# A change to a kernel

A Trainium2 kernel in raw Bass. Each change is traced through the code before it is run; then its result is given, and at the end why.

## The inputs

From the reference program:

~~~python
kernel_name = 'mk_seq_postln_d2_jaxref_r8_61a16f'
~~~

The reference program's inputs, by name, type and shape:

~~~text
L0_attn_hidden_states: float32 [4, 1024, 128]
L0_attn_Wq: float32 [128, 128]
L0_attn_Wk: float32 [128, 128]
L0_attn_Wv: float32 [128, 128]
L0_attn_conv_q: float32 [128, 4]
L0_attn_conv_k: float32 [128, 4]
L0_attn_conv_v: float32 [128, 4]
L0_attn_Wb: float32 [4, 128]
L0_attn_Wmix: float32 [4, 128]
L0_attn_norm_w: float32 [32]
L0_attn_Wo: float32 [128, 128]
L0_ffn_router_w: float32 [8, 128]
L0_ffn_w1: float32 [8, 256, 128]
L0_ffn_w2: float32 [8, 128, 256]
L1_attn_a_param: float32 [128]
L1_attn_w_in: float32 [8, 16, 16]
L1_attn_w_a: float32 [8, 16, 16]
L1_ffn_w1_w: float32 [512, 128]
L1_ffn_w1_s: float32 [512]
L1_ffn_w2_w: float32 [512, 128]
L1_ffn_w2_s: float32 [512]
L1_ffn_h1_w: float32 [512, 512]
L1_ffn_h1_s: float32 [512]
L1_ffn_h2_w: float32 [512, 512]
L1_ffn_h2_s: float32 [512]
L1_ffn_w3_w: float32 [128, 512]
L1_ffn_w3_s: float32 [128]
~~~

## The kernel

This version passes the check below. Parts that the changes do not touch are left out, as marked.

~~~python
from contextlib import ExitStack
import numpy as np
import concourse.bass as bass
import concourse.mybir as mybir
from concourse.alu_op_type import AluOpType as ALU
F32 = mybir.dt.float32
F32R = mybir.dt.float32r
U32 = mybir.dt.uint32
ACT = mybir.ActivationFunctionType
AX = mybir.AxisListType
B, L, D = 4, 1024, 128
NH, DK, C = 4, 32, 32
TOK = 128
NT = L // TOK
W = B * TOK
CN = TOK // C
CT = B * CN
NC = NT * CT
TAPS = 4
HALO = TAPS - 1
E, HID = 8, 256
# ... lines 22 to 26 left out
WM = 2 * E * HID
# ... lines 28 to 39 left out
def build(nc, io):
    ctx = ExitStack()
    with ctx:
# ... lines 43 to 82 left out
        gb = sb("gb", [128, 2, W]); yg = sb("yg", [128, 2, W]); hf = sb("hf", [128, 2, W])
# ... lines 84 to 105 left out
        fbl = sb("fbl", [128, FC, W], F32R); fbh = sb("fbh", [128, FC, W], F32R)
        wmh = sb("wmh", [128, WM], F32R); wml = sb("wml", [128, WM], F32R)
# ... lines 108 to 123 left out
        bank = [ps(f"bank{i}") for i in range(8)]
# ... lines 125 to 132 left out
        btanh = [a5[:, :], yg[:, 0, :]]
        btran = [oT[:, :], yg[:, 1, :]]
        kspread = [[spread[:, :, :, :], texp[:, :, :, :, :].rearrange("p s b h c -> p (s b) h c")],
                   [gb[:, :, :].rearrange("p s (g h c) -> p (s g) h c", h=NH, c=C),
# ... lines 137 to 152 left out
        def high_of(p):
            return part_of(p, wmh, wfh)
        def low_of(p):
            return part_of(p, wml, wfl)
        names = """w_in cst_in conv_in x_in pk_half pk_stored pk_loaded tb_in fw_in ws_in0 ws_in1 ws_hi ws_lo xs_in tt_stored
# ... lines 158 to 161 left out
            inv_in tinit t_diag t_mul t_step t_turned s_zero x_zero sp_step
            texp_ready turn_done turn_ready in_done x_f x_ready os_done s_ready o_copied
            mixl_done mix_act mix_o o_ready osq_done oss_done ors_done og_done wo_done x1_hi
            r_done lg_ready tk1 tk2 tk3 tk4 tk5 th_done tk6 tk7 gate_ready gtp_done gt_ready gt_stored
            gb_in0 gb_in1 up_done gelu_done hi1 lo0 lo1 dn_done yg_ready acc_ready
            lru_proj lru_t lru_a lru_m lru_l lru_mult lru_gx lru_b lru_scan hst_ready x3_hi x3_ready
            g_done u_done g_act glu_f glu_hi fa_ready h1_done h1_act h1_hi fb_ready h2_done h2_act h2_hi f2_ready f2_last
            w3_done out_stored""".split()
        S = {n: sem(n) for n in names}
        for n in "1234":
            for k in ("d", "sq", "var", "rs", "x"):
                S[k + n] = sem(f"ln{n}_{k}")
        S["y3"], S["mu3"] = sem("ln3_y"), sem("ln3_mu")
        START = """turn_done turn_ready x_ready os_done s_ready o_copied x1 d2
            dn_done hi1 lo0 lo1 gelu_done yg_ready acc_ready w3_done gt_ready rs3 d3 lg_ready mix_act
            hst_ready out_stored fa_ready h1_done h2_done fb_ready x4 o_ready rs4 d4 x3_ready
            g_act glu_f""".split()
        CREDIT = {n: 1 for n in START}
        def after(name, n):
            return S[name], n + CREDIT.get(name, 0)
        gate_rows_out = nc.dram_tensor("gt", (NT * E, W), F32, kind="Internal").ap()
        block = ctx.enter_context(nc.Block())
        V, A, P, G = nc.vector, nc.scalar, nc.tensor, nc.gpsimd
        def rep(ap, axis, n):
            shape = list(ap.shape)
            shape[axis] = n
            return ap.broadcast_to(shape)
        def heads(n):
            return rep(cst[:, C_HEAD:C_HEAD + 128].rearrange("p (o h c) -> p o h c", o=1, h=NH), 1, n)
        def f32(ap):
            return ap.bitcast(F32)
        def by_seq(ap):
            return ap.rearrange("p (b n) -> p b n", b=B)
        LN_EXP, LN, SILU = "natural_log_exp_and_others", "natural_log", "silu_and_others"
        def by_chunk(ap):
            return ap.rearrange("p (c i) -> p c i", c=CT)
        def need(eng, name, n):
            if n > 0:
                eng.wait_ge(S[name], n)
        def slot(t):
            return 1 if t % 2 == 0 or t >= LEAD else 0
        def x_slot(t):
            return 1 if t % 2 == 0 and t < LEAD else 0
        def low_slot(e):
            return (e % 2) * HC
        def high_slot(e):
            return ((e + 1) % 2) * HC
        def project_bank(t, m):
            return m if t < LEAD else 0 if (t, m) == (LEAD + 1, 2) else 4 + m
        def beta_bank(t):
            return 3 if t < LEAD else 1 if t == LEAD + 1 else 7
        def gate_bank(c):
# ... lines 214 to 219 stand in the diff
            return range(0, 16) if half == 0 else range(16, C - 1)
        def pack_slot(t):
            return 0 if t == 0 else 1 if t in (1, 3) else 2
        def schedule(eng, ramps, dense, tails, drain):
            ramps[0](0, LEAD)
            ramps[1](0, LEAD + 1)
            dense(0, 1, None)
            ramps[2](0, 1, LEAD + 2)
            dense(1, 2, None, 1)
            tails(0, 1, 2, None, 2)
            dense(2, 3, 0, 3)
            tails(1, 2, 3, 0, 4)
            dense(3, 4, 1, 5)
            with eng.Fori(3, NT - 2) as t:
                tails(t - 1, t, t + 1, t - 2)
                dense(t + 1, t + 2, t - 1)
            tails(NT - 3, NT - 2, NT - 1, NT - 4)
            dense(NT - 1, None, NT - 3)
            tails(NT - 2, NT - 1, None, NT - 3)
            drain(NT - 2, NT - 1)
        @block.sync
        def _(sp):
            def load_x(t):
                sp.dma_start(xt[:, :, :], io["xh"][:, bass.ds(t * B, B), :]).then_inc(S["x_in"], 16)
            def load_tb(t):
                sp.dma_start(tb[:, :, :, :].rearrange("p b n c -> p (b n) c"),
                             io["tt"][:, bass.ds(t * CT, CT), :]).then_inc(S["tb_in"], 16)
            def load_tile(t):
                sp.wait_ge(*after("o_ready", t))
                sp.dma_start(pk[:, :, 1:, :], io["pack"][:, bass.ds(t * CT, CT), :, :]).then_inc(S["pk_loaded"], 16)
                load_tb(t)
                sp.wait_ge(S["wo_done"], t)
                load_x(t)
            def store_out(t):
                sp.wait_ge(*after("x4", t + 1))
                sp.dma_start(io["out"][:, bass.ds(t * W, W)], f1[:, :]).then_inc(S["out_stored"], 16)
            def load_xs(t):
                need(sp, "beta_proj", t)
                need(sp, "xt_ready", t)
                sp.dma_start(xs[:, :, :], io["xh"][:, t * B:(t + 1) * B, :]).then_inc(S["xs_in"], 16)
            def load_piece(p):
                need(sp, "ws_lo", max([q + 1 for q in range(p) if PIECE_BUF[q] == PIECE_BUF[p]], default=0))
                if p == 1:
                    sp.wait_ge(S["wtap_f"], 1)
                sp.dma_start(buf_of(p)[:, :], part_of(p, io["wm"], io["wf"])).then_inc(S[f"ws_in{PIECE_BUF[p]}"], 16)
            def store_pack(t):
                c0 = 0
                need(sp, "kt_done", t + 1)
                need(sp, "qkv_act", 3 * t + 3)
                if t > LEAD:
                    need(sp, "gram_read", 2 * t + 1)
# ... lines 271 to 278 left out
            def store_tt(p):
                need(sp, "t_turned", p + 1)
                need(sp, "tt_stored", 16 * p)
                sp.dma_start(io["tt"][:, 2 * p * CT:2 * (p + 1) * CT, :], ttps[p // 3][:, :, :]).then_inc(S["tt_stored"], 16)
# ... lines 283 to 325 left out
            def load_gate(m, e, f):
# ... lines 327 to 334 left out
                if e > 1:
                    sp.wait_ge(*after("yg_ready", E * m + e - 1))
                sp.dma_start(gb[:, e % 2, :], gate_rows_out[bass.ds(m * E + e, 1), :].broadcast_to([128, W]))                    .then_inc(S[f"gb_in{e % 2}"], 16)
            def dense(m, a, f, inv=0):
                if m is not None:
                    for e in range(E):
                        load_gate(m, e, f)
                        if isinstance(m, int) and m == 0 and e in (1, 4):
                            load_piece(PIECES[NT - 1][1 if e == 1 else 2])
# ... lines 344 to 348 left out
            def tails(f, m, a, l, inv=0):
                if a is not None and (not isinstance(a, int) or a < NT - 1):
                    if isinstance(a, int) and a == 3:
# ... lines 352 to 363 left out
            sp.wait_ge(*after("out_stored", 16 * (NT + 1)))
        @block.tensor
        def _(pe):
            def mm(out, lhsT, rhs, start=True, stop=True, skip=False):
                return P.matmul(out, lhsT, rhs, start=start, stop=stop, skip_group_check=skip)
            def mm3(out, wh, wl, xh, xl, start=True, stop=True):
                mm(out, wh, xl, start=start, stop=False)
                mm(out, wl, xh, start=False, stop=False)
                return mm(out, wh, xh, start=False, stop=stop)
            def flat(ap):
                return ap.rearrange("p h c -> p (h c)")
            def beta(t):
# ... lines 376 to 380 left out
                mm(by_seq(bank[beta_bank(t)][:, :]), wsm[:, 0, :], xs[:, :, HALO:HALO + TOK]).then_inc(S["beta_proj"], 1)
            def project(t, m):
# ... lines 383 to 385 left out
                elif m < 2:
                    need(pe, "rs_ln", 2 * (t - 1) + m + 1)
                    if t == NT - 1:
                        pe.wait_ge(*after("gelu_done", 3 * E))
                        pe.wait_ge(*after("hi1", E))
                elif t != LEAD + 1:
                    need(pe, "gram_read", 2 * (t - 1) + 1)
                    if t == NT - 1:
                        pe.wait_ge(*after("yg_ready", E))
                o = project_bank(t, m)
                xh, xl = xsh[x_slot(t)], xsl[x_slot(t)]
                for k in range(TAPS):
                    i = mm3(by_seq(bank[o][:, :]), wtaph[:, m, k, :], wtapl[:, m, k, :],
                            xh[:, :, k:k + TOK], xl[:, :, k:k + TOK], start=k == 0, stop=k == TAPS - 1)
                i.then_inc(S["qkv_proj"], 1)
            def squares(t):
                for m in range(2):
                    pe.wait_ge(S["sq_done"], 2 * t + m + 1)
                    need(pe, "rs_ln", 2 * (t - 1) + m + 1)
                    mm(bank[4 + m][:, :], head_w, squ[slot(t)][m]).then_inc(S["ss_done"], 1)
            def gram(t, g):
                pe.wait_ge(S["kq_done"], 2 * t + 2)
                if t == NT - 1 and g:
# ... lines 409 to 414 left out
                for c in range(8):
                    i = mm(bank[6 + g][:, c * 64:(c + 1) * 64], flat(kspread[slot(t)][g][:, c, :, :]),
# ... lines 417 to 424 left out
            mm(bank[6][:, 0:D], vec[:, V_S3:V_S3 + 1].broadcast_to([128, 128]), ident).then_inc(S["s3_row"], 1)
# ... lines 426 to 433 left out
                        project(t + 1, 2)
                else:
                    project(t + 1, 0)
                gram(t, 0)
                gram(t, 1)
                if t == 1:
                    project(t + 1, 1)
                    project(t + 1, 2)
            pe.wait_ge(S["s_zero"], 1)
            pe.wait_ge(S["fw_in"], 32)
            pe.wait_ge(S["qkv_act"], 3 * LEAD)
            pe.wait_ge(S["bt_ready"], LEAD)
            def mean_product(n, t, src, bk):
                pe.wait_ge(S["y" + n], t + 1)
                mm(bank[bk][:, :], mean_w, src[:, :]).then_inc(S["mu" + n], 1)
            def var_product(n, t, src, bk):
                pe.wait_ge(S["sq" + n], t + 1)
                mm(bank[bk][:, :], mean_w, src[:, :]).then_inc(S["var" + n], 1)
            def delta_turn(t, n):
                pe.wait_ge(S["texp_ready"], CN * t + n + 1)
                pe.wait_ge(S["pk_loaded"], 16 * t)
                pe.wait_ge(*after("turn_ready", CN * t + n))
                for b in range(B):
                    i = mm(bank[0][:, b * 64:(b + 1) * 64], flat(texp[:, n % 2, b, :, :]),
                           flat(pk[:, b * CN + n, SKT:SATT + 1, :]))
                i.then_inc(S["turn_done"], 1)
            def delta_in(t, n):
                k = CN * t + n
                pe.wait_ge(S["pk_loaded"], 16 * t)
                pe.wait_ge(*after("s_ready", k))
                pe.wait_ge(*after("o_copied", k))
                for b in range(B):
                    i = mm(bank[2][:, b * 96:(b + 1) * 96], flat(sexp[:, b, :, :]),
                           flat(pk[:, b * CN + n, SI:SQ + 1, :]), start=b == 0, stop=False, skip=True)
                i.then_inc(S["in_done"], 1)
            def delta_state(t, n):
                k = CN * t + n
                pe.wait_ge(*after("turn_ready", k + 1))
                pe.wait_ge(*after("x_ready", k + 1))
                for b in range(B):
                    o = bank[2][:, b * 96:(b + 1) * 96].rearrange("p (s c) -> p s c", s=3)[:, 0:3:2, :]
                    i = mm(o, flat(xexp[:, b, :, :]), gs[:, b, :, :], start=False, stop=b == B - 1, skip=True)
                i.then_inc(S["os_done"], 1)
            def up(t, e):
                pe.wait_ge(*after("x1", t + 1))
                for c in range(HC):
                    pe.wait_ge(*after("gelu_done", 3 * (E * t + e) - 1 + c if e else 3 * E * t))
                    if c:
                        pe.wait_ge(*after("hi1", E * t + e))
                    o = O_UP + e * HID + c * 128
                    mm3(bank[4 + c][:, :], wmh[:, o:o + 128], wml[:, o:o + 128], x1h[:, :], x1l[:, :])\
# ... lines 485 to 503 stand in the diff
                pe.wait_ge(S["x_in"], 16 * a + 16)
                mm(by_seq(bank[3][:, :]), wsm[:, 1, :], xv).then_inc(S["mixl_done"], 1)
            def head_sums(a):
                pe.wait_ge(S["osq_done"], a + 1)
                pe.wait_ge(*after("o_copied", CN * a + CN))
                mm(bank[2][:, :], head_w, a2[:, :]).then_inc(S["oss_done"], 1)
            def attention_out(a):
                pe.wait_ge(S["og_done"], a + 1)
                mm(by_seq(bank[3][:, :]), centre_w[:, :], xv, stop=False)
                mm(bank[3][:, :], wsm[:, 2, :], a3[:, :], start=False).then_inc(S["wo_done"], 1)
            def attention_var(a):
                pe.wait_ge(S["ors_done"], 2 * a + 2)
                var_product("1", a, a2, 2)
            def lru_gates(m):
                pe.wait_ge(S["x2"], m + 1)
                mm(bank[0][:, :], wsm[:, 3, :], x2[:, :]).then_inc(S["lru_proj"], 1)
                mm(bank[1][:, :], wsm[:, 4, :], x2[:, :]).then_inc(S["lru_proj"], 1)
            def router(a):
                pe.wait_ge(S["x1_hi"], 2 * a + 1)
                for b in range(B):
                    i = mm(bank[2][:, b * E:(b + 1) * E], x1[:, b * TOK:(b + 1) * TOK], wr[:, :])
                i.then_inc(S["r_done"], 1)
            def gate_turn(a):
                pe.wait_ge(S["gate_ready"], a + 1)
                for b in range(B):
                    i = mm(bank[3][0:E, b * TOK:(b + 1) * TOK], gate[:, b, :], ident)
                i.then_inc(S["gtp_done"], 1)
            def ramp1(a, s):
                pe.wait_ge(S["x_zero"], 1)
                project(s, 1)
                delta_in(a, 0)
                beta(s)
                delta_turn(a, 0)
                project(s, 2)
                delta_state(a, 0)
                delta_turn(a, 1)
                squares(s)
                delta_in(a, 1)
                project(s + 1, 0)
                delta_state(a, 1)
                delta_turn(a, 2)
                mix_gate(a)
                delta_in(a, 2)
                gram(s, 0)
                delta_state(a, 2)
                delta_turn(a, 3)
                gram(s, 1)
                delta_in(a, 3)
                beta(s + 1)
                delta_state(a, 3)
                project(s + 1, 1)
# ... lines 555 to 561 left out
                attention_var(a)
                gram(s, 0)
                router(a)
                pe.wait_ge(S["ws_lo"], WM // PIECE)
                pe.wait_ge(S["rs_ln"], 2 * (s + 1))
                up(a, 0)
                gate_turn(a)
                gram(s, 1)
            def ramp3(m, a, s):
                project(s, 0)
                head_sums(a)
                var_product("2", m, m2, 1)
                project(s, 1)
                attention_out(a)
                lru_gates(m)
                squares(s)
                attention_var(a)
                project(s, 2)
                router(a)
                beta(s)
                pe.wait_ge(S["lru_t"], 2 * m + 2)
                mean_product("3", m, m1, 0)
                pe.wait_ge(S["ws_lo"], WM // PIECE)
                pe.wait_ge(S["rs_ln"], 2 * (s + 1))
                up(a, 0)
                gate_turn(a)
                gram(s, 0)
                gram(s, 1)
                var_product("3", m, m2, 1)
                pe.wait_ge(*after("d3", m + 1))
                pe.wait_ge(*after("rs3", 2 * m + 1))
            def dense(m, a, f, inv=0):
                if a is not None:
                    pe.wait_ge(*after("lg_ready", a))
                    if isinstance(m, int) and m == 0:
                        pe.wait_ge(S["qkv_act"], 3 * (LEAD + 2))
                        pe.wait_ge(S["bt_ready"], LEAD + 2)
                    delta_turn(a, 0)
                if isinstance(m, int) and m in (0, 1):
                    pe.wait_ge(S["ws_lo"], WM // PIECE)
                    pe.wait_ge(S["rs_ln"], 2 * (LEAD + 2 + m))
                for e in range(E):
                    if m is not None:
                        if not isinstance(m, int) or m > 1 or e:
                            up(m, e)
                        if isinstance(m, int) and m in (0, 1) and e == 0:
                            pe.wait_ge(S["gram_read"], 2 * (LEAD + 2 + m))
                    if e == 0 and f is not None:
                        output_product(f)
                    if a is not None:
                        (delta_state if e % 2 else delta_in)(a, e // 2)
# ... lines 613 to 619 stand in the diff
                        delta_turn(a, e // 2 + 1)
                    if f is not None and e == E - 1:
                        if a is not None:
                            pe.wait_ge(*after("mix_act", a + 1))
                        var_product("4", f, f2, 3)
                if m is not None:
                    down(m, E - 1)
            def output_product(f):
                for c in range(FC):
                    pe.wait_ge(S["f2_ready"], FC * f + c + 1)
                    w = O_W3 + c * 128
                    i = mm3(bank[6][:, :], wfh[:, w:w + 128], wfl[:, w:w + 128], fah[:, c, :], fal[:, c, :],
                            start=c == 0, stop=c == FC - 1)
                i.then_inc(S["w3_done"], 1)
# ... lines 634 to 639 stand in the diff
                if c == 1:
                    pe.wait_ge(*after("d4", f if not isinstance(f, int) or f < NT - 1 else f - 1))
                    pe.wait_ge(*after("yg_ready", E * (f + 2 if not isinstance(f, int) or f < NT - 2 else NT)))
                mm3(bank[up_bank(c)][:, :], wfh[:, u:u + 128], wfl[:, u:u + 128], x3h[:, :], x3l[:, :])\
                    .then_inc(S["u_done"], 1)
            def hidden(f, o, base, xh, xl, ready, done, chunks=range(FC)):
                for c, p in [(c, p) for c in chunks for p in (o, o + 1)]:
                    if o == 0 and p == 0:
                        pe.wait_ge(*after(ready, FC * f + c + 1))
                    if base == O_H2 and c == 0:
                        pe.wait_ge(S["h1_act"], FC * f + p + 1)
                    w = base + c * FF + p * 128
                    i = mm3(bank[4 + p][:, :], wfh[:, w:w + 128], wfl[:, w:w + 128], xh[:, c, :], xl[:, c, :],
                            start=c == 0, stop=c == FC - 1)
                    if c == FC - 1:
                        i.then_inc(S[done], 1)
            def tails(f, m, a, l, inv=0):
                if f is not None:
                    last = f + 2 if m is not None else NT
                    if isinstance(f, int) and f == 0:
                        pe.wait_ge(S["ws_lo"], NPIECE)
                    pe.wait_ge(*after("x3_ready", f + 1))
                    pe.wait_ge(*after("gelu_done", 3 * E * last))
                    pe.wait_ge(*after("hi1", E * last))
                    glu(f, 0)
                if f is not None:
                    glu(f, 1)
                if a is not None:
                    head_sums(a)
                if f is not None:
                    glu(f, 2)
                if m is not None:
                    var_product("2", m, m2, 1)
                if f is not None:
                    glu(f, 3)
                    pe.wait_ge(*after("g_act", FC * f + FC - 1))
                    pe.wait_ge(*after("glu_f", FC * f + FC - 1))
                    hidden(f, 0, O_H1, fah, fal, "fa_ready", "h1_done")
                    pe.wait_ge(*after("glu_f", FC * f + FC))
                if a is not None:
                    if l is not None:
                        pe.wait_ge(*after("rs4", 2 * l + 1))
                    attention_out(a)
                if m is not None:
                    lru_gates(m)
                if f is not None:
                    hidden(f, 2, O_H1, fah, fal, "fa_ready", "h1_done", range(2))
                if a is not None:
                    attention_var(a)
                if f is not None:
                    hidden(f, 2, O_H1, fah, fal, "fa_ready", "h1_done", range(2, FC))
                if f is not None:
                    hidden(f, 0, O_H2, fbh, fbl, "fb_ready", "h2_done", range(2))
# ... lines 693 to 697 left out
                if f is not None:
                    hidden(f, 0, O_H2, fbh, fbl, "fb_ready", "h2_done", range(2, FC))
                if m is not None:
                    var_product("3", m, m2, 1)
                if f is not None:
                    hidden(f, 2, O_H2, fbh, fbl, "fb_ready", "h2_done")
                if a is not None:
                    gate_turn(a)
                leaving = isinstance(f, int) and f == NT - 2
# ... lines 707 to 711 left out
            def drain(l, f):
                def output_part(t, c, low_first=True):
                    w = O_W3 + c * 128
                    wh, wl, xh, xl = wfh[:, w:w + 128], wfl[:, w:w + 128], fah[:, c, :], fal[:, c, :]
                    if low_first:
                        pe.wait_ge(S["f2_ready"], FC * t + c + 1)
                        return mm3(bank[2][:, :], wh, wl, xh, xl, start=c == 0, stop=c == FC - 1)
                    pe.wait_ge(S["h2_hi"], FC * t + c + 1)
                    mm(bank[2][:, :], wl, xh, start=False, stop=False)
                    mm(bank[2][:, :], wh, xh, start=False, stop=False)
                    pe.wait_ge(S["f2_last"], 1)
                    return mm(bank[2][:, :], wh, xl, start=False, stop=True)
# ... lines 724 to 740 left out
                hidden(f, 0, O_H2, fbh, fbl, "fb_ready", "h2_done")
                for p in (2, 3):
                    pe.wait_ge(S["h1_act"], FC * f + p + 1)
                    for c in range(FC):
                        w = O_H2 + c * FF + p * 128
                        i = mm3(bank[4 + p][:, :], wfh[:, w:w + 128], wfl[:, w:w + 128], fbh[:, c, :], fbl[:, c, :],
# ... lines 747 to 752 left out
                for g in range(2):
                    c = slice(g * W // 2, (g + 1) * W // 2)
                    pe.wait_ge(S["sq4"], f + 1 + g)
                    mm(bank[3 - 3 * g][:, 0:W // 2], mean_w, f2[:, c]).then_inc(S["var4"], 1)
            schedule(pe, (ramp1, ramp2, ramp3), dense, tails, drain)
        @block.scalar
        def _(act):
# ... lines 760 to 763 left out
            def heads_in(t, m):
                s, p = slot(t), last_in(slot, t)
                act.wait_ge(S["qkv_proj"], 3 * t + m + 1)
                bk = bank[project_bank(t, m)]
                if t == NT - 1 and m == 0:
                    act.wait_ge(*after("dn_done", E))
                    act.wait_ge(*after("yg_ready", E))
                if m < 2:
                    need(act, "kq_done", 2 * p + 2)
                    need(act, "gram_done", 2 * p + 2)
                    A.activation(kq[s][m], bk[:, :], ACT.Silu).then_inc(S["qkv_act"], 1)
                    act.wait_ge(S["qkv_act"], 3 * t + m + 1)
                    A.activation(squ[s][m], kq[s][m], ACT.Square).then_inc(S["sq_done"], 1)
                else:
                    need(act, "pk_stored", 16 * last_in(pack_slot, t))
                    A.activation(pks[t][:, :, SV, :], by_chunk(bk[:, :]), ACT.Silu).then_inc(S["qkv_act"], 1)
            def beta_in(t):
                act.wait_ge(S["beta_proj"], t + 1)
                need(act, "beta_tmp", last_in(slot, t) + 1)
                if t == NT - 1:
# ... lines 784 to 826 left out
            def rstd_ln(n, t, bk, dst):
                act.wait_ge(S["var" + n], t + 1)
                A.activation(dst[:, :], bank[bk][:, :], ACT.Ln, bias=eps).then_inc(S["rs" + n], 1)
# ... lines 830 to 854 left out
            def lru_decay(m):
                if isinstance(m, int) and m == 0:
# ... lines 857 to 932 left out
            def dense(m, a, f, inv=0):
                for e in range(E):
                    if m is not None:
# ... lines 936 to 945 left out
                        if e == 0 and isinstance(m, int) and m in (0, 1):
                            act.wait_ge(S["gram_done"], 2 * (LEAD + 2 + m))
                        if e == 1 and isinstance(m, int) and m in (0, 1):
                            act.wait_ge(S["pk_stored"], 16 * (LEAD + 1 + m))
                        A.activation(fbh[:, s, :], bank[4][:, :], ACT.Gelu).then_inc(S["gelu_done"], 1)
# ... lines 951 to 955 left out
                        A.activation(fbh[:, s + 1, :], bank[5][:, :], ACT.Gelu).then_inc(S["hi1"], 1)
# ... lines 957 to 965 left out
            def silu(f, c):
                act.wait_ge(S["g_done"], FC * f + c + 1)
                act.wait_ge(*after("glu_f", FC * f + max(c - 1, 0)))
                A.activation(gb[:, c % 2, :], bank[gate_bank(c)][:, :], ACT.Silu,
# ... lines 970 to 985 left out
            def tails(f, m, a, l, inv=0):
                F_, M_, A_, L_ = f is not None, m is not None, a is not None, l is not None
                if F_:
                    A.preload_act_table_set(SILU)
                    act.wait_ge(*after("yg_ready", E * (f + 2 if M_ else NT) - 1))
# ... lines 991 to 993 left out
                if F_:
                    act.wait_ge(*after("yg_ready", E * (f + 2 if M_ else NT)))
# ... lines 996 to 1071 left out
        def _(pool):
# ... lines 1073 to 1075 left out
            def solve(p, rows):
                apm, tpm = apms[p], tpms[p // 3]
                for j in rows:
# ... lines 1079 to 1086 left out
                    G.tensor_tensor(m, a, r, ALU.mult).then_inc(S["t_mul"], 1)
# ... lines 1088 to 1090 left out
            def solve_init(p):
                tpm = tpms[p // 3]
                if p == 3:
                    pool.wait_ge(S["ws_lo"], NPIECE)
                    pool.wait_ge(S["qkv_proj"], 3 * NT)
# ... lines 1096 to 1100 left out
            def t_spread(a, n):
                if isinstance(a, int) and a == 0:
# ... lines 1103 to 1109 left out
                G.tensor_tensor(texp[:, n % 2, :, :, :], rep(src[:, :, n:n + 1, :], 2, NH), heads(B), ALU.mult)\
# ... lines 1111 to 1130 left out
            def dense(m, a, f, inv=0):
                for e in range(E):
                    if m is not None:
                        k = E * m + e
                        pool.wait_ge(*after("hi1", k + 1))
                        if e == 0 and isinstance(m, int) and m in (0, 1):
                            pool.wait_ge(S["pk_half"], 16 * (m + 1))
                        sh, sl = high_slot(e) + 1, low_slot(e) + 1
                        G.tensor_tensor(fbl[:, sl, :], hf[:, 1, :], f32(fbh[:, sh, :]), ALU.subtract)\
                            .then_inc(S["lo1"], 1)
                        if e:
                            pool.wait_ge(*after("yg_ready", k))
# ... lines 1143 to 1146 left out
                            G.tensor_tensor(acc[:, :], (x1 if e == 1 else acc)[:, :], yg[:, (e - 1) % 2, :], ALU.add)\
# ... lines 1148 to 1152 left out
                    if isinstance(m, int) and m == 0 and e < E - 1:
# ... lines 1154 to 1160 left out
            def tails(f, m, a, l, inv=0):
                if f is not None:
# ... lines 1163 to 1170 left out
                    for o in range(FC):
# ... lines 1172 to 1176 left out
                        G.tensor_tensor(fbl[:, o, :], hf[:, o % 2, :], f32(fbh[:, o, :]), ALU.subtract)\
                            .then_inc(S["fb_ready"], 1)
                if a is not None and (not isinstance(a, int) or a < NT - 1):
# ... lines 1180 to 1186 left out
            def drain(l, f):
# ... lines 1188 to 1191 left out
                for o in range(FC):
                    pool.wait_ge(S["h1_hi"], FC * f + o + 1)
                    G.tensor_tensor(fbl[:, o, :], hf[:, o % 2, :], f32(fbh[:, o, :]), ALU.subtract)\
# ... lines 1195 to 1201 left out
        def _(dve):
            tt, ts, stt = V.tensor_tensor, V.tensor_scalar, V.scalar_tensor_tensor
            dve.wait_ge(S["conv_in"], 32)
            tt(wtap[:, :, :, :], rep(wqkv[:, :, :].rearrange("p m (o n) -> p m o n", o=1), 2, TAPS),
               conv[:, :, :, :], ALU.mult).then_inc(S["wtap_f"], 1)
            dve.wait_ge(S["wtap_hi"], 1)
            tt(wtapl[:, :, :, :], wtap[:, :, :, :], f32(wtaph[:, :, :, :]), ALU.subtract).then_inc(S["wtap_done"], 1)
            def split_x(t):
# ... lines 1210 to 1214 left out
                tt(xsl[x][:, :, :], xs[:, :, :], f32(xsh[x][:, :, :]), ALU.subtract).then_inc(S["xt_ready"], 1)
            def unit_rows(t):
# ... lines 1217 to 1219 left out
                for m in range(2):
                    dve.wait_ge(S["rs_act"], 2 * t + m + 1)
                    tt(pack[:, :, SK + m, :], by_chunk(kq[s][m]), by_chunk(squ[s][m]), ALU.mult).then_inc(S["kq_done"], 1)
                dve.wait_ge(S["kq_done"], 2 * t + 1)
                V.transpose(pack[:, :, SKT, :], pack[:, :, SK, :]).then_inc(S["kt_done"], 1)
            def beta_rows(t):
# ... lines 1226 to 1229 left out
                ts(beta_tok[:, t * CT:(t + 1) * CT], btran[s][:, 0:W:C], 0.5, 0.5, ALU.mult, ALU.add)\
                    .then_inc(S["beta_tok_done"], 1)
            def gram_rows(t, g):
                pack = pks[t]
                bk = bank[6 + g][:, :].rearrange("p (c s i) -> p c s i", c=8, s=2)
# ... lines 1235 to 1238 left out
                tt(pack[:, g * 8:(g + 1) * 8, SATT, :], bk[:, :, 1, :],
                   rep(causal.rearrange("p (o i) -> p o i", o=1), 1, 8), ALU.mult)
                tt(kkp[:, c0:c0 + 8, :], bk[:, :, 0, :],
                   rep(beta_tok[:, t * CT + g * 8:t * CT + g * 8 + 8].rearrange("p (c o) -> p c o", o=1), 2, C),
                   ALU.mult).then_inc(S["gram_read"], 1)
# ... lines 1244 to 1261 left out
            def centre_rows(w, total, name, count):
                V.tensor_reduce(total, w, AX.X, ALU.add).then_inc(S[name + "_sum"], 1)
                dve.wait_ge(S[name + "_sum"], count)
                ts(total, total, -1.0 / D, None, ALU.mult).then_inc(S[name + "_mean"], 1)
                dve.wait_ge(S[name + "_mean"], count)
                tt(w, w, rep(total.rearrange("p (g o) -> p g o", o=1), 2, D), ALU.add).then_inc(S[name + "_cen"], 1)
            def split_pieces(pieces):
                for p in pieces:
                    dve.wait_ge(*loaded(p))
                    if p in CENTRED:
                        w = buf_of(p)[:, :].rearrange("p (g o) -> p g o", o=D)
                        if p == NM:
                            tt(w, w, rep(s3row[:, :].rearrange("p (g o) -> p g o", g=1), 1, FC), ALU.mult)\
# ... lines 1275 to 1281 left out
                    tt(low_of(p), buf_of(p)[:, :], f32(high_of(p)), ALU.subtract).then_inc(S["ws_lo"], 1)
# ... lines 1283 to 1289 left out
            def softplus_log():
# ... lines 1291 to 1294 left out
                sp_op(tt(col(4), col(1), col(3), ALU.mult))
                sp_op(tt(col(5), col(4), col(4), ALU.mult))
                sp_op(ts(col(6), col(5), 1.0 / 17, 1.0 / 15, ALU.mult, ALU.add))
                for k in (13, 11, 9, 7, 5, 3, 1):
                    sp_op(tt(col(7), col(6), col(5), ALU.mult))
                    sp_op(ts(col(6), col(7), 1.0 / k, None, ALU.add))
                sp_op(tt(col(7), col(6), col(4), ALU.mult))
                sp_op(ts(col(8), ap, 0.0, None, ALU.max))
                sp_op(stt(col(9), col(7), 2.0, col(8), ALU.mult, ALU.add))
                sp_op(ts(col(10), col(9), -4.0, None, ALU.mult))
                sp_op(ts(col(11), col(9), -8.0, None, ALU.mult))
            split_x(0)
            dve.wait_ge(S["w_in"], 32)
            stt(col(0), ap, -1.0, ap, ALU.mult, ALU.max).then_inc(S["sp_step"], 1)
            dve.wait_ge(S["cst_in"], 16)
            tt(centre_w[:, :], ident, mean_w, ALU.subtract).then_inc(S["cen_ready"], 1)
# ... lines 1311 to 1315 left out
            V.tensor_copy(s3row[:, :], bank[6][:, 0:D]).then_inc(S["s3_read"], 1)
            split_x(1)
            centre_rows(wsm[:, 2:3, :], wsum[:, 20:21], "wo", 1)
            for t in range(LEAD):
                unit_rows(t)
                if t == LEAD - 1:
                    split_pieces(PIECES[t - 1][2:])
                    solve_in(1)
                if t + 2 <= LEAD:
                    split_x(t + 2)
                beta_rows(t)
                if t != 1 and t != LEAD - 1:
                    split_pieces(PIECES[t][:2])
                if t == LEAD - 1:
                    solve_out(0)
                    V.memset(spread[:, 0:B, :, :], 0.0).then_inc(S["x_zero"], 1)
                gram_rows(t, 0)
                gram_rows(t, 1)
                if t == 1:
                    solve_diag(0)
                    solve_in(0)
                    split_pieces(PIECES[t][:2])
                if t < LEAD - 2:
                    split_pieces(PIECES[t][2:])
            split_pieces(PIECES[LEAD - 1][:2])
            def centre(n, t, buf, bk):
                dve.wait_ge(S["mu" + n], t + 1)
                tt(buf[:, :], buf[:, :], bank[bk][:, :], ALU.subtract).then_inc(S["d" + n], 1)
            def scale(n, t, buf, rs, out):
                dve.wait_ge(*after("rs" + n, 2 * t + 2) if n in "34" else (S["rs" + n], 2 * t + 2))
                return tt(out[:, :], buf[:, :], rs[:, :], ALU.mult)
            def delta_x(t, n):
                k = CN * t + n
                dve.wait_ge(S["in_done"], k + 1)
                ob = bank[2][:, 0:384].rearrange("p (b s c) -> p b s c", b=B, s=3)
                tt(xf, pk[:, n:CT:CN, SV, :], ob[:, :, 1, :], ALU.subtract).then_inc(S["x_f"], 1)
                dve.wait_ge(S["x_f"], k + 1)
                for h in range(NH):
                    i = V.transpose(xexp[32 * h:32 * h + 32, :, h, :], xf[32 * h:32 * h + 32, :, :])
                i.then_inc(S["x_ready"], 1)
            def delta_out(t, n):
                k = CN * t + n
                dve.wait_ge(*after("os_done", k + 1))
                ob = bank[2][:, 0:384].rearrange("p (b s c) -> p b s c", b=B, s=3)
                for h in range(NH):
                    i = V.transpose(sexp[32 * h:32 * h + 32, :, h, :], ob[32 * h:32 * h + 32, :, 0, :])
                i.then_inc(S["s_ready"], 1)
                tt(a3[:, :].rearrange("p (b n c) -> p b n c", b=B, n=CN)[:, :, n, :], ob[:, :, 2, :],
                   pk[:, n:CT:CN, SV, :], ALU.subtract).then_inc(S["o_copied"], 1)
            def gated(m, e):
                k = E * m + e
                dve.wait_ge(*after("dn_done", k + 1))
                dve.wait_ge(S[f"gb_in{e % 2}"], 16 * (E // 2 * m + e // 2 + 1))
                dve.wait_ge(*after("acc_ready", (E - 1) * m + max(e - 1, 0)))
                tt(yg[:, e % 2, :], bank[6][:, :], gb[:, e % 2, :], ALU.mult).then_inc(S["yg_ready"], 1)
            def mix(a):
                dve.wait_ge(*after("o_copied", CN * a + CN))
                dve.wait_ge(*after("mix_act", a + 1))
                stt(a3[:, :], a4[:, :], 1.0, a3[:, :], ALU.add, ALU.mult).then_inc(S["mix_o"], 1)
            def mix_end(a):
                dve.wait_ge(S["mix_o"], a + 1)
                stt(by_chunk(a1[:, :]), by_chunk(a3[:, :]), 0.5, pk[:, :, SV, :], ALU.mult, ALU.add)\
                    .then_inc(S["o_ready"], 1)
            def head_scale(a):
                dve.wait_ge(S["ors_done"], 2 * a + 2)
                stt(a3[:, :], a1[:, :], vec[:, V_NORM:V_NORM + 1], a5[:, :], ALU.mult, ALU.mult)\
                    .then_inc(S["og_done"], 1)
            def lru_gx(m):
                dve.wait_ge(S["lru_t"], 2 * m + 1)
                stt(m1[:, :], m1[:, :], 1.0, x2[:, :], ALU.add, ALU.mult).then_inc(S["lru_gx"], 1)
            def lru_m(m):
                dve.wait_ge(S["lru_a"], 2 * m + 1)
                ts(m4[:, :], m4[:, :], 1.0, -1e-19, ALU.subtract, ALU.min).then_inc(S["lru_m"], 1)
            def lru_input(m):
                lru_gx(m)
                lru_m(m)
            def lru_scan(m):
                dve.wait_ge(S["lru_mult"], m + 1)
                dve.wait_ge(S["lru_gx"], m + 1)
                stt(m1[:, :], m1[:, :], 0.5, m4[:, :], ALU.mult, ALU.mult).then_inc(S["lru_b"], 1)
                dve.wait_ge(S["lru_b"], m + 1)
                dve.wait_ge(*after("hst_ready", m))
                for b in range(B):
                    c = slice(b * TOK, (b + 1) * TOK)
                    i = V.tensor_tensor_scan(m2[:, c], m3[:, c], m1[:, c], hst[:, b:b + 1], ALU.mult, ALU.add)
                i.then_inc(S["lru_scan"], 1)
                dve.wait_ge(S["lru_scan"], m + 1)
                V.tensor_copy(hst[:, :], m2[:, TOK - 1:W:TOK]).then_inc(S["hst_ready"], 1)
                tt(m1[:, :], m2[:, :], x2[:, :], ALU.add).then_inc(S["y3"], 1)
            def attention_sum(a):
                dve.wait_ge(*after("gelu_done", 3 * E * a))
                scale("1", a, bank[3], a4, x1).then_inc(S["x1_hi"], 1)
            def attention_high(a):
                dve.wait_ge(S["x1_hi"], 2 * a + 1)
                V.tensor_copy(x1h[:, :], x1[:, :]).then_inc(S["x1_hi"], 1)
            def attention_low(a):
                dve.wait_ge(S["x1_hi"], 2 * a + 2)
                tt(x1l[:, :], x1[:, :], f32(x1h[:, :]), ALU.subtract).then_inc(S["x1"], 1)
            def attention_norm(a):
                attention_sum(a)
                attention_high(a)
                attention_low(a)
            def top_two(a):
                dve.wait_ge(S["r_done"], a + 1)
                V.tensor_copy(lg[:, :, :], bank[2][:, 0:B * E].rearrange("p (b e) -> p b e", b=B))\
                    .then_inc(S["lg_ready"], 1)
                dve.wait_ge(*after("lg_ready", a + 1))
                V.memset(mf[:, :, :], 0.0)
                for b in range(B):
# ... lines 1425 to 1427 left out
                tt(gw[:, :, 1], mx[:, :, 0], mx[:, :, 1], ALU.subtract).then_inc(S["tk3"], 1)
# ... lines 1429 to 1434 left out
                for s in range(2):
                    i = tt(gt2[:, :, s, :], rep(iota[:, :].rearrange("p (o e) -> p o e", o=1), 1, B),
                           rep(mf[:, :, s:s + 1], 2, E), ALU.is_equal)
                i.then_inc(S["tk5"], 1)
            def gate_weights(a):
                dve.wait_ge(S["th_done"], a + 1)
                ts(gw[:, :, 1], gw[:, :, 0], -0.5, 0.5, ALU.mult, ALU.add).then_inc(S["tk6"], 1)
                dve.wait_ge(S["tk6"], 2 * a + 1)
                ts(gw[:, :, 0], gw[:, :, 0], 0.5, 0.5, ALU.mult, ALU.add).then_inc(S["tk6"], 1)
                dve.wait_ge(S["tk6"], 2 * a + 2)
                dve.wait_ge(S["tk5"], a + 1)
                for s in range(2):
                    i = tt(gt2[:, :, s, :], gt2[:, :, s, :], rep(gw[:, :, s:s + 1], 2, E), ALU.mult)
                i.then_inc(S["tk7"], 1)
                dve.wait_ge(S["tk7"], a + 1)
                tt(gate[:, :, :], gt2[:, :, 0, :], gt2[:, :, 1, :], ALU.add).then_inc(S["gate_ready"], 1)
# ... lines 1451 to 1486 left out
            def ramp3(m, a, s):
# ... lines 1488 to 1498 left out
                tt(kspread[slot(s)][1], rep(pks[s][:, 8:16, SK:SK + 1, :], 2, NH), heads(8), ALU.mult)\
# ... lines 1500 to 1506 left out
            def dense(m, a, f, inv=0):
                for e in range(E):
                    if isinstance(m, int) and m == 0 and e == 3:
                        split_x(NT - 1)
                    if isinstance(m, int) and m == 0 and e in (1, 2, 4, 6):
                        p = (1, 2, 4, 6).index(e)
                        split_pieces((PIECES[NT - 2][2:] + PIECES[NT - 1])[p:p + 1])
# ... lines 1514 to 1520 left out
                    if m is not None:
                        k = E * m + e
                        sh, sl = high_slot(e), low_slot(e)
                        dve.wait_ge(*after("gelu_done", 3 * k + 2))
                        dve.wait_ge(*after("dn_done", E * m + max(e - 1, 0)))
                        if e == 0 and isinstance(m, int) and m in (0, 1):
                            dve.wait_ge(S["pk_half"], 16 * (m + 1))
                        tt(fbl[:, sl, :], hf[:, 0, :], f32(fbh[:, sh, :]), ALU.subtract).then_inc(S["lo0"], 1)
# ... lines 1529 to 1532 left out
                    if e == 0 and f is not None:
                        dve.wait_ge(*after("w3_done", f + 1))
                        dve.wait_ge(*after("out_stored", 16 * f))
                        tt(f1[:, :], bank[6][:, :], x3[:, :], ALU.add).then_inc(S["d4"], 1)
                    if e == 0:
                        x = m - 1 if m is not None else f + 1 if f is not None else NT
                        if not isinstance(x, int) or 0 <= x < NT:
# ... lines 1540 to 1545 left out
                            tt(x3l[:, :], x3[:, :], f32(x3h[:, :]), ALU.subtract).then_inc(S["x3_ready"], 1)
# ... lines 1547 to 1554 left out
                if m is not None:
                    dve.wait_ge(*after("acc_ready", (E - 1) * (m + 1)))
                    dve.wait_ge(*after("yg_ready", E * (m + 1)))
                    tt(m1[:, :], acc[:, :], yg[:, (E - 1) % 2, :], ALU.add).then_inc(S["d2"], 1)
            def tails(f, m, a, l, inv=0):
                F_, M_, A_, L_ = f is not None, m is not None, a is not None, l is not None
                def glu(c):
# ... lines 1562 to 1564 left out
                    if c == 0 and isinstance(f, int) and f == 0:
                        dve.wait_ge(S["tt_stored"], 48)
                    if c == 0:
                        dve.wait_ge(*after("lo1", E * (f + 2 if M_ else NT)))
                    dve.wait_ge(*after("fa_ready", FC * f + max(c - 1, 0)))
                    stt(hf[:, c % 2, :], bank[up_bank(c)][:, :], vec[:, V_S2 + c:V_S2 + c + 1],
                        gb[:, c % 2, :], ALU.mult, ALU.mult).then_inc(S["glu_f"], 1)
# ... lines 1572 to 1577 left out
                def hi1(o):
                    if F_:
                        hi(o, "h1_act", "h1_hi", fbh, "h2_done", FC * f)
# ... lines 1581 to 1612 left out
                if isinstance(m, int) and m == NT - 1:
# ... lines 1614 to 1617 left out
                    tt(x3l[:, :], x1[:, :], f32(x3h[:, :]), ALU.subtract).then_inc(S["x3_ready"], 1)
# ... lines 1619 to 1624 left out
            def drain(l, f):
                def product(c):
# ... lines 1627 to 1633 left out
                    stt(hf[:, c % 2, :], bank[up_bank(c)][:, :], vec[:, V_S2 + c:V_S2 + c + 1],
                        gb[:, c % 2, :], ALU.mult, ALU.mult).then_inc(S["glu_f"], 1)
# ... lines 1636 to 1641 left out
                tt(f1[:, :], bank[2][:, :], x3[:, :], ALU.add).then_inc(S["d4"], 1)
# ... lines 1643 to 1647 left out
                for o in range(FC):
                    dve.wait_ge(*after("h2_done", FC * f))
                    high("h1_act", FC * f + o + 1, "h1_hi", fbh, o)
# ... lines 1651 to 1654 left out
                tt(fal[:, FC - 1, :], hf[:, 1, :], f32(fah[:, FC - 1, :]), ALU.subtract).then_inc(S["f2_last"], 1)
# ... lines 1656 to 1658 left out
                for c in halves:
                    tt(f1[:, c], bank[2][:, c], x1[:, c], ALU.add).then_inc(S["d4"], 1)
                for g, c in enumerate(halves):
                    dve.wait_ge(*after("rs4", 2 * f + g + 3))
                    tt(f1[:, c], f1[:, c], f3[:, c], ALU.mult).then_inc(S["x4"], 1)
            schedule(dve, (ramp1, ramp2, ramp3), dense, tails, drain)
def _layout(a):
# ... lines 1666 to 1669 left out
    xh = np.stack([xp[b, t * TOK:t * TOK + TOK + HALO].T for t in range(NT) for b in range(B)], axis=1)
# ... lines 1671 to 1710 left out
def program(nc, ins):
    io = {n: nc.dram_tensor(f"in_{n}", v.shape, F32, kind="ExternalInput").ap() for n, v in ins.items()}
    io["out"] = nc.dram_tensor("out_0", (128, NT * W), F32, kind="ExternalOutput").ap()
    io["pack"] = nc.dram_tensor("pack", (128, NC, NPACK - 1, C), F32, kind="Internal").ap()
    io["tt"] = nc.dram_tensor("tt", (128, NC, C), F32, kind="Internal").ap()
    build(nc, io)
def kernel(**inputs):
# ... lines 1718 to 1724 left out
    return out.reshape(128, NT, B, TOK).transpose(2, 1, 3, 0).reshape(B, L, D)
~~~

## The check

Each version is built for the chip and then run in the instruction-level simulator with its race detector on. The run must end, and the outputs must be finite and agree with the reference within bounds. A version can fail by a data race, a semaphore race, a deadlock, NaN or inf, wrong values, a read of memory that it has not written, or a refusal by the build. The simulator fills memory that was never written with NaN and refuses most reads of bytes that still belong to an earlier tile.

## Change 1, to the kernel above

~~~diff
--- before.py
+++ after.py
@@ -214,6 +214,8 @@
             return 4 + 3 * (c % 2)
         def up_bank(c):
             return 5 + c % 2
+        def down_bank(e):
+            return 7 - e % 2
         def last_in(which, t):
             return max([p for p in range(t) if which(p) == which(t)], default=-1)
         def steps(half):
@@ -485,19 +487,21 @@
                         .then_inc(S["up_done"], 1)
             def down(t, e):
                 pe.wait_ge(*after("lo0", E * t + e + 1))
-                pe.wait_ge(*after("yg_ready", E * t + e))
+                if e:
+                    pe.wait_ge(*after("yg_ready", E * t + e - 1))
+                bk = bank[down_bank(e)]
                 for c in range(HC):
                     o, sh, sl = O_DN + (e * HC + c) * 128, high_slot(e) + c, low_slot(e) + c
                     if c == 1 and e == E - 1:
                         pe.wait_ge(*after("hi1", E * t + e + 1))
-                        mm(bank[6][:, :], wml[:, o:o + 128], fbh[:, sh, :], start=False, stop=False)
-                        mm(bank[6][:, :], wmh[:, o:o + 128], fbh[:, sh, :], start=False, stop=False)
+                        mm(bk[:, :], wml[:, o:o + 128], fbh[:, sh, :], start=False, stop=False)
+                        mm(bk[:, :], wmh[:, o:o + 128], fbh[:, sh, :], start=False, stop=False)
                         pe.wait_ge(*after("lo1", E * t + e + 1))
-                        i = mm(bank[6][:, :], wmh[:, o:o + 128], fbl[:, sl, :], start=False, stop=True)
+                        i = mm(bk[:, :], wmh[:, o:o + 128], fbl[:, sl, :], start=False, stop=True)
                         break
                     if c == 1:
                         pe.wait_ge(*after("lo1", E * t + e + 1))
-                    i = mm3(bank[6][:, :], wmh[:, o:o + 128], wml[:, o:o + 128], fbh[:, sh, :], fbl[:, sl, :],
+                    i = mm3(bk[:, :], wmh[:, o:o + 128], wml[:, o:o + 128], fbh[:, sh, :], fbl[:, sl, :],
                             start=c == 0, stop=c == HC - 1)
                 i.then_inc(S["dn_done"], 1)
             def mix_gate(a):
@@ -613,7 +617,7 @@
                     if a is not None and e == 4:
                         mix_gate(a)
                     if m is not None and e:
-                        if f is not None and e == 1:
+                        if f is not None and e == 2:
                             pe.wait_ge(*after("d4", f + 1))
                         down(m, e - 1)
                     if a is not None and e % 2 and e < E - 1:
@@ -634,6 +638,8 @@
             def glu(f, c):
                 pe.wait_ge(*after("g_act", FC * f + max(c - 1, 0)))
                 g, u = O_G + c * 128, O_U + c * 128
+                if c == 1:
+                    pe.wait_ge(*after("yg_ready", E * (f + 2 if not isinstance(f, int) or f < NT - 2 else NT) - 1))
                 mm3(bank[gate_bank(c)][:, :], wfh[:, g:g + 128], wfl[:, g:g + 128], x3h[:, :], x3l[:, :])\
                     .then_inc(S["g_done"], 1)
                 pe.wait_ge(*after("glu_f", FC * f + max(c - 1, 0)))
~~~

### Trace

1. The hunks in order.
   - (a) Adds `down_bank(e) = 7 - e % 2`: bank 7 for even e, bank 6 for odd e.
   - (b) `down(t, e)` writes `bk = bank[down_bank(e)]` instead of `bank[6]`. Its yg_ready wait goes from count E·t+e to E·t+e-1, and is dropped at e=0.
   - (c) In the tensor queue's `dense`, the d4 wait moves from the e==1 trip to e==2.
   - (d) `glu(f, 1)` gains a yg_ready wait on E·(tiles)-1 before it writes `gate_bank(1)`, which is bank 7.

2. Units of the waits. `yg_ready` is in START, so `after("yg_ready", n)` waits for n+1. The credit means n real products by `gated` have finished. The old `down(0, 1)` therefore needed one finished `gated`, namely `gated(0, 0)`. The new one needs count 0, which holds at once. New `down(0, 2)` needs count 1, and `down(0, 7)` needs 6.

3. Does `down(t, 0)` find bank 7 free, having lost its wait? For t=0, the last bank 7 user before `dense(0, 1, None)` is `gram(s, 1)`. The tensor queue waits `gram_read` at 2·(LEAD+2) on trip e=0, and `down(0, 0)` is issued on trip 1, after it. For t=1 the same wait stands at 2·(LEAD+3). For later tiles the earlier bank 7 users include `glu` with odd c, read by the Scalar engine's `silu`. The tensor queue waits `g_act` and `glu_f` in `tails`: `glu(f, 3)` is followed by a wait on g_act FC·f+FC-1 and, later, on glu_f FC·f+FC, and glu_f consumes the `gb` that silu wrote. Line 1562-1564 is left out, but that product reads `gb` as its input. Bank 7's entry is covered by these.

4. Does the moved d4 wait still protect bank 6? `output_product(f)` writes bank 6 on trip 0. The first `down` into bank 6 is now `down(m, 1)`, issued on trip 2, exactly where the wait now stands. `down(m, 0)` goes to bank 7 and does not need it.

5. Hunk (d): in `tails`, `glu(f, 1)` writes bank 7, last written by `down(t, 6)`. Its reader would be the seventh product of the tile, count E·n-1. Count and bank agree with the intended design, and the later wait on E·n before `up_bank(1)`, bank 6, is unchanged. `tails` emits no deadlock here, because `dense` has already issued every `down` that these products need.

6. Who reads the down result? The Vector line is `tt(yg[:, e % 2, :], bank[6][:, :], gb[:, e % 2, :], ALU.mult)` in `gated`. It is printed in full, and no hunk touches it. So it still reads bank 6 for every e.

7. Trips by hand, t=0.
   - e=0: `down` writes bank 7, increments dn_done, and `gated(0, 0)` reads bank 6. With f=None that bank holds what the last `gram(s, 0)` left there: finite, but not the expert's output.
   - e=1: `down` writes bank 6 and `gated(0, 1)` reads bank 6: right.
   - e=2: `down` writes bank 7, and `gated` reads bank 6, expert 1's result.
   - e=6: bank 7 is written, bank 6 is read.
   - e=7: bank 6 both ways.

   Four of the eight experts enter `acc` with wrong data. No unwritten bytes are read.

8. Is the wrong read at least ordered with the next write of bank 6? `gated(0, 0)` waits dn_done for `down(0, 0)`. `down(0, 1)` writes bank 6 and waits only yg_ready count 0, lo0 count 2 and lo1 count 2 (plus what precedes it on the queue).
   - lo1: the Pool engine's `dense` emits lo1 for e=1 before its own `yg_ready` wait, so lo1 count 2 does not imply `gated(0, 0)`.
   - lo0: the Vector engine's `dense` emits lo0 for e=1 after a wait on `dn_done` of max(e-1, 0)=0, so it may run before `down(0, 0)` has finished.
   - up: `up(0, 2)` needs gelu_done and hi1, Scalar work on expert 1.

   None of the printed waits names `gated(0, 0)`.

9. Could Vector program order close it? The call site of `gated` is in left-out lines. The printed lo0 wait asks for only e-1 finished downs, which would be redundant if `gated(e-1)`, needing e, stood ahead of it. That points to `gated(e-1)` following lo0(e). Then the lo0 increment that frees `down(e)` precedes the read. `delta_in(a, 1)`, ahead of `down(0, 1)`, waits on `o_copied`, whose placement relative to `gated` is likewise not printed.

10. Last trip and the plain case. In `dense(NT - 1, None, NT - 3)` there is no delta work. `down(t, 7)` is issued right after `down(t, 6)`. Its waits are yg_ready E·t+6 (products 0 to 5), lo0, hi1 and lo1 for expert 7. `gated(t, 6)` starts only when `down(t, 6)` completes and reads bank 6 over all columns and partitions, while `down(t, 7)` writes them. The Trainium skill states that a TensorE write and a VectorE read in one bank and quadrant at once raise a PSUM collision and corrupt the reader. The old wait on E·t+7 was the one that kept them apart.

11. Do odd reads add anything? `gated(t, 1)` reads bank 6 while `down(t, 2)` writes bank 7, and `down(t, 3)` waits for count E·t+2, which includes `gated(t, 1)`. That half is sound.

12. Weighing. The reader was left on bank 6 while the writer alternates. Wrong values are certain at the end on every schedule. Before that comparison, the relaxed wait, which is safe only if reader and writer alternate together, lets `down` for odd e overwrite bank 6 while `gated` for the preceding even e reads it. The race detector should meet this in the first dense tile. The forecast is a PSUM data race, with wrong values as the fallback if the unseen call site happens to order the pair.

Verdict before the run: it fails with a data race (chance of passing: 2 in 100).

### Result

The version failed with a data race.

~~~text
PsumBankConflict: PSUM bank conflict (core 0): PE WRITE(bank6) and the earlier DVE READ(bank6) both use PSUM bank 6, partitions 0-31, and nothing orders them: the earlier instruction is DVE instruction #248 and engine PE is only synchronized with DVE instructions through #247.
Prior Instruction I-6861 : DVE TensorTensor wait:S[acc_ready]>=1 out=[dt.float32@yg_77_set:[[1024, 128], [1, 512]]] in=[dt.float32@bank6_set:[[512, 128], [1, 512]], dt.float32@gb_76_set:[[1024, 128], [1, 512]]] op=AluOpType.mult  update:S[yg_ready]++1
Current Instruction I-1200 :  PE Matmult wait:S[yg_ready]>=1 out=[dt.float32@bank6_set:[[512, 128], [1, 512]]] in=[dt.float32r@fbl_106_set+1024:[[2048, 128], [1, 512]], dt.float32r@wmh_108_set+2304:[[4096, 128], [1, 128]]] start_tensor_calc=True stop_tensor_calc=False tile_size=(128, 128) tile_position=(0, 0) 
~~~

## Trying a fix

Steps 6 and 8 found it: DVE #248, waiting `acc_ready>=1`, is `gated(0, 0)` still reading bank 6; the PE Matmult, waiting `yg_ready>=1`, is `down(0, 1)`, while PE is synchronized only through #247. A repair must make the reader follow `down_bank(e)`; restoring the wait would leave wrong values.

~~~diff
--- before.py
+++ after.py
@@ -1374,5 +1374,5 @@
                 dve.wait_ge(S[f"gb_in{e % 2}"], 16 * (E // 2 * m + e // 2 + 1))
                 dve.wait_ge(*after("acc_ready", (E - 1) * m + max(e - 1, 0)))
-                tt(yg[:, e % 2, :], bank[6][:, :], gb[:, e % 2, :], ALU.mult).then_inc(S["yg_ready"], 1)
+                tt(yg[:, e % 2, :], bank[down_bank(e)][:, :], gb[:, e % 2, :], ALU.mult).then_inc(S["yg_ready"], 1)
             def mix(a):
                 dve.wait_ge(*after("o_copied", CN * a + CN))
~~~

Each product now reads the bank its `down` wrote, and the wait for product e-2 guards that bank's next writer. Bank 7 at e=0 is covered by `gram_read` for tiles 0 and 1, and later by `output_product(f)`, which waits for `f2_ready`. `glu(f, 1)` waits for product 6. The remaining risk is a left-out reader or an ordering that leaned on the old wait; that seems small. Chance of passing: 88 in 100.

The patched version passed the check.

The run confirms that pointing the reader at `down_bank(e)` cures the conflict and gives agreeing values; the patched version was not run on a chip. It adds no wait and gives up no overlap or part of the change. The statement made with the fix that `f2_ready` covers bank 7 for later tiles rests on left-out lines, where `h2_done`'s readers stand: likely, and not tested alone. No printed line shows another place to mend.

## Why change 1 failed

The Trainium skill's PSUM page gives the deciding rule: two engines must not touch one bank and quadrant at once; on a chip an overlap raises `PSUM_COLLISION` and gives the reader wrong data. Before the change reader and writer shared bank 6, and the wait of `down(t, e)` on `yg_ready` count E·t+e, so on `gated(t, e-1)`, kept them apart.

The trace in hindsight. The forecast was right: steps 6 and 8 decide the case and hold.

Step 10 is false in "`down(t, 7)` is issued right after `down(t, 6)`": in `dense(NT - 1, None, NT - 3)` f is set, so `var_product("4", f, f2, 3)` with its `sq4` wait stands between them. That pair is unproved and not run.

Step 3's "Bank 7's entry is covered by these" is also wrong. After `glu`, `hidden(f, 2, ...)` writes `bank[4 + p]` with p = 3, which is bank 7, and the `g_act` and `glu_f` waits do not cover that product's reader. The `f2_ready` waits in `output_product(f)` stand ahead of the next `down` and likely cover it, since that reader is in left-out lines; step 3 does not name them. This did not decide the run.

Step 9 guessed the place of `gated`, whose call site is in left-out lines, from the printed lo0 wait. The run settles that neither `o_copied` nor another wait orders the pair. The failing run stopped before the comparison that would show the wrong values of step 7; the patched version lacks that fault.

To carry over. When a change alternates the PSUM bank of a producer and relaxes its wait by one trip, check that every reader of the result alternates by the same rule, because the relaxed wait is safe only if it does.
